# A change to a kernel

A Trainium2 kernel in raw Bass. Each change is traced through the code before it is run; then its result is given, and at the end why.

## The inputs

From the reference program:

~~~python
kernel_name = 'mk_vit_tower_postln_d1_tok_img256_r4_4946d8'
~~~

The reference program's inputs, by name, type and shape:

~~~text
x: float32 [32, 64, 64, 1]
L0_tok_p_w: float32 [3, 32]
L0_tok_p_b: float32 [32]
L0_tok_fw1: float32 [4, 32, 32, 12, 12, 2]
L0_tok_fw2: float32 [4, 32, 32, 12, 12, 2]
L0_tok_w_w: float32 [4, 32, 32]
L0_tok_w_b: float32 [4, 32]
L0_tok_bn_g: float32 [4, 32]
L0_tok_bn_b: float32 [4, 32]
L0_tok_q_w: float32 [32, 1]
L0_tok_q_b: float32 [1]
L0_attn_Wq: float32 [4, 64, 64]
L0_attn_Wk: float32 [4, 64, 64]
L0_attn_Wv: float32 [4, 64, 64]
L0_attn_Wo: float32 [4, 64, 64]
L0_attn_bo: float32 [4, 64]
L0_attn_ln1_g: float32 [4, 64]
L0_attn_ln1_b: float32 [4, 64]
L0_attn_W1: float32 [4, 64, 256]
L0_attn_b1: float32 [4, 256]
L0_attn_W2: float32 [4, 256, 64]
L0_attn_b2: float32 [4, 64]
L0_attn_ln2_g: float32 [4, 64]
L0_attn_ln2_b: float32 [4, 64]
L0_ffn_sW1: float32 [64, 64]
L0_ffn_sb1: float32 [64]
L0_ffn_sW2: float32 [64, 128]
L0_ffn_sb2: float32 [128]
L0_ffn_sW3: float32 [128, 64]
L0_ffn_sb3: float32 [64]
L0_ffn_eW1: float32 [4, 64, 128]
L0_ffn_eb1: float32 [4, 128]
L0_ffn_eW2: float32 [4, 128, 64]
L0_ffn_eb2: float32 [4, 64]
L0_ffn_eW3: float32 [4, 64, 64]
L0_ffn_eb3: float32 [4, 64]
L0_ffn_gW: float32 [64, 4]
L0_ffn_gb: float32 [4]
~~~

## The kernel

This version passes the check below. Parts that the changes do not touch are left out, as marked.

~~~python
import numpy as np
import concourse.bass as bass
from concourse import mybir
from contextlib import ExitStack
LAYERS = 4
BATCH = 32
S = 64
CH = 32
MODES = 12
Q = 32
P = 128
PAIRS = BATCH // 2
EPS = 1e-5
T_FWD_Y, T_FRONT_Y, T_FWD_X, T_INV_X, T_INV_Y, T_AVERAGE, T_FIRST, T_PICK, T_SIGN, T_ALL = \
    0, 64, 128, 640, 896, 1024, 1152, 1280, 1312, 1313
W_LIFT, W_CONV, W_PARAMS = 0, 128, 256
def x_of(layout, quadrant, chunk):
    a, c = chunk // 4, chunk % 4
    return 16 * a + 4 * quadrant + c if layout == 0 else 16 * quadrant + 4 * a + c
def constants():
    two_pi = 2.0 * np.pi / S
    y = np.arange(S)
# ... lines 23 to 28 left out
    fwd_y = np.tile(both_y.reshape(2, Q, Q).transpose(1, 0, 2).reshape(Q, 2 * Q), (4, 1))
# ... lines 30 to 34 left out
    for layout in range(2):
        for xh in range(2):
            for i in range(4):
                for k in range(8):
                    angle = two_pi * x_of(layout, i, 8 * xh + k) * freq
                    for b in range(2):
                        cols = slice(b, 2 * MODES, 2)
                        fwd_x[layout, 0, b, xh, i, k, :, 0, cols] = np.cos(angle)
                        fwd_x[layout, 0, b, xh, i, k, :, 1, cols] = -np.sin(angle)
# ... lines 44 to 59 left out
    average = np.tile(np.eye(CH), (4, 4)) / 4.0
# ... lines 61 to 65 left out
    sign = np.tile(np.repeat([1.0, -1.0], CH), 2)[:, None]
# ... lines 67 to 80 left out
    one = np.ones(S)
    grid_spec = np.zeros((2, 2, MODES, 2, 3, MODES))
    for f, (fx, fy) in enumerate(((lines, one), (one, lines), (one, one))):
        both = np.einsum("jk,m->jkm", wave_x @ fx, wave_y @ fy)
# ... lines 85 to 90 left out
def tower_layout(x, p_w, p_b, fw1, fw2, w_w, w_b, bn_g, bn_b, q_w, q_b):
# ... lines 92 to 99 left out
    conv = np.tile(w_w.transpose(1, 0, 2).reshape(CH, LAYERS * CH), (4, 1))
# ... lines 101 to 103 left out
    weights = np.concatenate([lift.reshape(P, P), conv, np.tile(params, (4, 1))], axis=1)
    lift_rows = np.tile(np.concatenate([p_w.ravel(), p_b])[None], (P, 1))
    return [np.ascontiguousarray(a) for a in (pixels, turned, weights, lift_rows, modes)]
def tower_kernel(nc, pixels, turned, weights, lift_rows, modes, table, grid, grid_spectra, tower_out):
    f32 = mybir.dt.float32
    ALU = mybir.AluOpType
    ACT = mybir.ActivationFunctionType
    L = LAYERS
    RING = 4
    KW = MODES * 2 * CH
    KYP = MODES // 2
    OCT = 4
    QUADS = 8
    UNITS = 4 * OCT
    FU = PAIRS // 2
    BLK = 16 * 2 * S
    with ExitStack() as ctx:
        def sb(name, shape):
            return ctx.enter_context(nc.sbuf_tensor(name, shape, f32))
        def sem(name):
            return ctx.enter_context(nc.semaphore(name))
        V = sb("V", [P, 16 * BATCH * S])
        MZ = sb("MZ", [P, MODES * 512])
        A = sb("A", [P, 8192])
# ... lines 128 to 131 left out
        m_proj = sb("m_proj", [P, Q])
        stats = sb("stats", [P, 4 * UNITS, 6])
        small = sb("small", [P, 24])
        ps = ctx.enter_context(nc.psum_tensor("ps", [P, 4096], f32))
# ... lines 136 to 148 left out
        Vk = V[:, :].rearrange("p (k n) -> p k n", k=16)
        Vm = V[:, :].rearrange("p (m r n) -> p m r n", m=4, r=4)
        T = [A[:, BLK * i:BLK * (i + 1)] for i in range(3)]
        Y = A[:, 6144:8192]
        G = [A[:, 2048 * i:2048 * (i + 1)] for i in range(4)]
        T3 = A[:, 0:6144].rearrange("p (s k b h c) -> p b h s k c", s=3, k=16, b=2, h=2)
        W = [(r_ky[:, KW * k:KW * (k + 1)] if k < RING else A[:, KW * (k - RING):KW * (k - RING + 1)])
# ... lines 156 to 160 left out
        def bank(i, n=1):
            return ps[:, 512 * i:512 * (i + n)]
        def half_of_x(quad):
            return 4 * (quad % 2) if quad < 2 else 4 * (1 - quad % 2)
        def half_of_u(q, r):
            return 4 * (r % 2) if q == OCT - 1 else 4 * (r // 2)
# ... lines 167 to 186 left out
        s_G = sem("s_G")
        s_half = sem("s_half")
        s_U = sem("s_U")
        s_V = sem("s_V")
# ... lines 191 to 202 left out
        def at_least(eng, s, n):
            if n > 0:
                eng.wait_ge(s, n)
        block = ctx.enter_context(nc.Block())
        @block.sync
        def _(sp):
# ... lines 209 to 213 left out
            def load_modes(l, ky):
                sp.dma_start(W[ky].rearrange("p k n -> p (k n)"), modes[l * MODES + ky]).then_inc(s_rload[ky], 16)
            def load_features(q):
                for f in range(4):
                    src = (grid[4 * f - 4:4 * f, :] if f else pixels).rearrange("p (k n) -> p k n", k=16)
                    sp.dma_start(Vk[f:P:Q, 0:15, 512 * q:512 * (q + 1)],
                                 src[:, 0:15, 512 * q:512 * (q + 1)]).then_inc(s_feat[q], 16)
            for ky in range(RING):
                load_modes(0, ky)
# ... lines 223 to 228 left out
            for f in range(4):
                src = grid[4 * f - 4:4 * f, :] if f else pixels
                sp.dma_start(V[f:P:Q, BLK * 15:], src[:, BLK * 15:]).then_inc(s_feat_last, 16)
            for l in range(1, L):
                for ky in range(RING):
# ... lines 234 to 247 left out
            def negate(l, ky):
                pool.wait_ge(s_rload[ky], 16 * (l + 1))
                nc.gpsimd.tensor_scalar(W[ky][:, :, 0:CH], W[ky][:, :, 0:CH], sign, 0.0, ALU.mult, ALU.add).then_inc(s_rky, 1)
# ... lines 251 to 267 left out
        def _(act):
# ... lines 269 to 271 left out
            for l in range(L):
# ... lines 273 to 277 left out
                for q in range(OCT):
                    for r in range(4):
                        for h in range(2):
                            act.wait_ge(s_U, 2 * (UNITS * l + 4 * q + r) + h + 1)
                            nc.scalar.activation(Vm[:, 2 * h:2 * h + 2, r, 512 * q:512 * (q + 1)],
                                                 bank(half_of_u(q, r) + 2 * h, 2).rearrange("p (m n) -> p m n", m=2),
                                                 ACT.Identity, bias=w_bias[l]).then_inc(s_V, 1)
                act.wait_ge(s_bn, 3 * l + 3)
                nc.scalar.activation(small[:, 10:11], small[:, 9:10], ACT.Sqrt).then_inc(s_sqrt, 1)
            act.wait_ge(s_pbias, 1)
            for i in range(0, UNITS, 2):
                act.wait_ge(s_proj, i + 2)
                nc.scalar.activation(A[:, 512 * i:512 * (i + 1)], bank(i % 8), ACT.Identity,
                                     bias=small[:, 14:15], scale=1.0).then_inc(s_ua, 1)
        @block.vector
        def _(dve):
            chain = [0]
            def link(ins):
                chain[0] += 1
                ins.then_inc(s_chain, 1)
                dve.wait_ge(s_chain, chain[0])
            nc.vector.memset(ps[:, :], 0.0).then_inc(s_zero, 1)
            dve.wait_ge(s_const, 80)
            wide = [P, MODES, CH]
            def lift_row(f, shape):
                return l_rows[:, CH * f:CH * (f + 1)].unsqueeze(1).broadcast_to(shape)
            fixed, term = (t.rearrange("p (k c) -> p k c", c=CH) for t in (l_fixed, l_term))
            dve.wait_ge(s_lift, 2)
            nc.vector.transpose(l_yt.rearrange("p (k i) -> p i k", i=PAIRS),
                                bank(0).rearrange("p (i x) -> p i x", x=Q)).then_inc(s_lyt, 1)
            nc.vector.tensor_copy(lift_w[:, :], bank(2)[:, 0:CH]).then_inc(s_lyt, 1)
            for f in range(3):
                link(nc.vector.tensor_tensor(term if f else fixed, lift_row(f + 1, wide),
                                             l_grid[:, MODES * f:MODES * (f + 1)].unsqueeze(2).broadcast_to(wide), ALU.mult))
                if f:
                    link(nc.vector.tensor_tensor(fixed, fixed, term, ALU.add))
            dve.wait_ge(s_lspec, 1)
            for ky in range(MODES):
                grid3 = l_grid3[ky % 2].rearrange("p (i c) -> p i c", c=CH)
                if ky % 3:
                    dve.wait_ge(s_lift0, ky - ky // 3)
                else:
                    link(nc.vector.tensor_tensor(grid3, lift_row(0, three),
                                                 l_spec[:, PAIRS * ky:PAIRS * (ky + 1)].unsqueeze(2).broadcast_to(three),
                                                 ALU.mult))
                link(nc.vector.tensor_tensor(grid3, grid3, l_fixed[:, CH * ky:CH * (ky + 1)].unsqueeze(1).broadcast_to(three),
                                             ALU.add))
                nc.vector.transpose(MZ[:, 512 * ky:512 * (ky + 1)], l_grid3[ky % 2]).then_inc(s_min, 1)
            for l in range(L):
                def turn(n):
                    dve.wait_ge(s_relu, PAIRS * (l - 1) + n + 1)
                    if n >= 3:
                        dve.wait_ge(s_fy, FU * (l - 1) + (n - 3) // 2 + 1)
                    nc.vector.transpose(T[n % 3].rearrange("p (k n) -> p k n", k=16), Vk[:, :, P * n:P * (n + 1)]).then_inc(s_T, 1)
                def spectra_y(u, p):
                    dve.wait_ge(s_fy, FU * (l - 1) + u + 1)
                    at_least(dve, s_fx, PAIRS * (l - 1) + 2 * u + p - 1)
                    src = bank(0, 4).rearrange("p (i s k c) -> p s c i k", i=4, s=2, k=8)[:, p]
                    nc.vector.transpose(Y[:, 1024 * p:1024 * (p + 1)].rearrange("p (c i k) -> p c i k", i=4, k=8), src).then_inc(s_Y, 1)
                def spectra_x(u):
                    dve.wait_ge(s_fx, PAIRS * (l - 1) + 2 * u + 2)
                    src = bank(4 + 2 * (u % 2), 2).rearrange("p (i n) -> p i n", i=2)[:, :, 0:MODES * CH]
                    dst = MZ[:, :].rearrange("p (k i s) -> p i k s", i=PAIRS, s=Q)[:, 2 * u:2 * u + 2]
                    nc.vector.transpose(dst, src.rearrange("p i (c k) -> p i k c", c=CH)).then_inc(s_S, 1)
                if l:
                    turn(0)
                    turn(1)
                    turn(2)
                    for u in range(FU):
                        spectra_y(u, 0)
                        spectra_y(u, 1)
                        for n in range(2 * u + 3, min(2 * u + 5, PAIRS)):
                            turn(n)
                        spectra_x(u)
                for k in range(KYP):
                    dve.wait_ge(s_mix, KYP * l + k + 1)
                    src = bank(2 * (k % 4), 2).rearrange("p (h j b) -> p b h j", h=2, b=BATCH)
                    dst = MZ[:, 1024 * k:1024 * (k + 1)].rearrange("p (b h j) -> p b h j", h=2, j=16)
                    nc.vector.transpose(dst, src).then_inc(s_Z, 1)
                def spread_x(quad):
                    dve.wait_ge(s_X, QUADS * l + quad + 1)
                    if quad >= 4:
                        dve.wait_ge(s_U, 2 * (UNITS * l + 4 * (quad // 2 - 1)))
                    nc.vector.transpose(G[quad % 4].rearrange("p (x o) -> p x o", o=CH),
                                        bank(half_of_x(quad), 4).rearrange("p (s x) -> p x s", x=S)).then_inc(s_G, 1)
                def moments(q, r):
                    dve.wait_ge(s_V, 2 * (UNITS * l + 4 * q + r + 1))
                    for m in range(4):
                        last = nc.vector.bn_stats(stats[:, 16 * q + 4 * r + m, :], Vm[:, m, r, 512 * q:512 * (q + 1)])
                    last.then_inc(s_stats, 1)
                spread_x(0)
                spread_x(1)
                for q in range(OCT):
                    if q + 1 < OCT:
                        spread_x(2 * q + 2)
                    moments(q, 0)
                    moments(q, 1)
                    if q + 1 < OCT:
                        spread_x(2 * q + 3)
                    moments(q, 2)
                    moments(q, 3)
                dve.wait_ge(s_stats, UNITS * (l + 1))
                nc.vector.bn_aggr(small[:, 2:4], stats[:, :, :].rearrange("p n s -> p (n s)")).then_inc(s_bn, 1)
                dve.wait_ge(s_bn, 3 * l + 1)
                dve.wait_ge(s_avg, 2 * l + 1)
                link(nc.vector.tensor_copy(small[:, 5:7], bank(0)[:, 0:2]))
                link(nc.vector.tensor_tensor(small[:, 7:8], small[:, 2:3], small[:, 5:6], ALU.subtract))
                nc.vector.tensor_tensor(small[:, 4:5], small[:, 7:8], small[:, 7:8], ALU.mult).then_inc(s_bn, 1)
                dve.wait_ge(s_avg, 2 * l + 2)
                nc.vector.tensor_scalar(small[:, 9:10], bank(1)[:, 0:1], small[:, 6:7], EPS, ALU.add, ALU.add).then_inc(s_bn, 1)
                dve.wait_ge(s_bn, 3 * l + 3)
                dve.wait_ge(s_sqrt, l + 1)
                link(nc.vector.reciprocal(small[:, 11:12], small[:, 10:11]))
                link(nc.vector.tensor_tensor(small[:, 12:13], small[:, 11:12], small[:, 11:12], ALU.mult))
                link(nc.vector.tensor_tensor(small[:, 13:14], small[:, 12:13], small[:, 9:10], ALU.mult))
                link(nc.vector.tensor_scalar(small[:, 12:13], small[:, 13:14], -0.5, 1.5, ALU.mult, ALU.add))
                link(nc.vector.tensor_tensor(small[:, 13:14], small[:, 12:13], small[:, 11:12], ALU.mult))
                link(nc.vector.tensor_tensor(small[:, 0:1], small[:, 13:14], bn_gain[l], ALU.mult))
                link(nc.vector.tensor_tensor(small[:, 12:13], small[:, 0:1], small[:, 5:6], ALU.mult))
                nc.vector.tensor_tensor(small[:, 1:2], bn_bias[l], small[:, 12:13], ALU.subtract).then_inc(s_norm, 1)
                dve.wait_ge(s_norm, l + 1)
            link(nc.vector.tensor_tensor(small[:, 15:16], small[:, 0:1], q_gain, ALU.mult))
            nc.vector.tensor_scalar(m_proj[:, :], pick, small[:, 15:16], None, ALU.mult).then_inc(s_pick, 1)
            nc.vector.tensor_tensor(small[:, 16:17], small[:, 1:2], q_gain, ALU.mult).then_inc(s_pick, 1)
            dve.wait_ge(s_proj, 1)
            nc.vector.tensor_scalar(small[:, 14:15], bank(4)[:, 0:1], q_bias, None, ALU.add).then_inc(s_pbias, 1)
            dve.wait_ge(s_pbias, 1)
            for i in range(1, UNITS, 2):
                dve.wait_ge(s_proj, i + 2)
                nc.vector.tensor_scalar(A[:, 512 * i:512 * (i + 1)], bank(i % 8), small[:, 14:15], None, ALU.add).then_inc(s_uv, 1)
        @block.tensor
        def _(pe):
            pe.wait_ge(s_zero, 1)
            pe.wait_ge(s_const, 80)
            nc.tensor.matmul(bank(2)[:, 0:CH], lift, conv_w[0], start=True, stop=True).then_inc(s_lift, 1)
            for j in range(4):
                b2, xh = j // 2, j % 2
                last = nc.tensor.matmul(bank(0)[Q * j:Q * (j + 1), :], front_y[:, Q * b2:Q * (b2 + 1)],
                                        l_turned[:, 512 * xh:512 * (xh + 1)], start=True, stop=True)
            last.then_inc(s_lift, 1)
            pe.wait_ge(s_lyt, 1)
            for ri in range(2):
                last = nc.tensor.matmul(bank(1)[:, 0:MODES * PAIRS], fwd_x[0][ri],
                                        l_yt[:, MODES * PAIRS * ri:MODES * PAIRS * (ri + 1)], start=ri == 0, stop=ri == 1)
            last.then_inc(s_lift, 1)
            for l in range(L):
                layout = l % 2
                def forward_y(u):
                    at_least(pe, s_Y, PAIRS * (l - 1) + 2 * u)
                    pe.wait_ge(s_T, PAIRS * (l - 1) + 2 * u + 2)
                    slots = (slice(0, 2), slice(0, 3, 2), slice(1, 3))[u % 3]
                    for yh in range(2):
                        for j in range(4):
                            for i in range(4):
                                rows = slice(Q * i, Q * (i + 1))
                                last = nc.tensor.matmul(bank(i)[Q * j:Q * (j + 1), :].rearrange("p (s k c) -> p s k c", s=2, k=8),
                                                        fwd_y[rows, Q * yh:Q * (yh + 1)],
                                                        T3[rows, j // 2, yh, slots, 8 * (j % 2):8 * (j % 2) + 8, :],
                                                        start=yh == 0, stop=yh == 1, tile_position=(Q * i, Q * j))
                    last.then_inc(s_fy, 1)
                def forward_x(u, p):
                    pe.wait_ge(s_Y, PAIRS * (l - 1) + 2 * u + p + 1)
                    at_least(pe, s_S, FU * (l - 1) + u - 1)
                    y = Y[:, 1024 * p:1024 * (p + 1)].rearrange("p (c s) -> p c s", s=Q)
                    pair = 1 - p if u % 3 == 1 else p
                    for ri in range(2):
                        last = nc.tensor.matmul(bank(4 + 2 * (u % 2) + pair)[:, 0:MODES * CH], fwd_x[layout][ri],
                                                y[:, :, MODES * ri:MODES * (ri + 1)], start=ri == 0, stop=ri == 1)
                    last.then_inc(s_fx, 1)
                if l:
                    pe.wait_ge(s_norm, l)
                    forward_y(0)
                    for u in range(FU):
                        forward_x(u, 0)
                        forward_x(u, 1)
                        if u + 1 < FU:
                            forward_y(u + 1)
                    pe.wait_ge(s_S, FU * l)
                else:
                    pe.wait_ge(s_lyt, 2)
                for k in range(KYP):
                    if l == 0:
                        pe.wait_ge(s_min, 2 * k + 2)
                    pe.wait_ge(s_rky, l * MODES + 2 * k + 2)
                    if k >= 4:
                        pe.wait_ge(s_Z, KYP * l + k - 3)
                    for kx in range(MODES):
                        for par in range(2):
                            for kxh in range(2):
                                rows = slice(64 * kxh, 64 * (kxh + 1))
                                ky = 2 * k + par
                                src = MZ[rows, 512 * ky:512 * (ky + 1)].rearrange("p (i s) -> p i s", s=Q)[:, :, 2 * kx:2 * kx + 2]
                                out = bank(2 * (k % 4) + kxh)[64 * par:64 * (par + 1), BATCH * kx:BATCH * (kx + 1)]
                                last = nc.tensor.matmul(out.rearrange("p (i b) -> p i b", b=2),
                                                        W[ky][rows, kx, :], src, start=True, stop=True, tile_position=(64 * kxh, 64 * par))
                    last.then_inc(s_mix, 1)
                def inverse_x(quad):
                    base = half_of_x(quad)
                    for k in range(KYP):
                        for par in range(2):
                            rows = slice(64 * par, 64 * (par + 1))
                            at = 512 * (base + 2 * par) + P * k
                            last = nc.tensor.matmul(ps[:, at:at + P], MZ[rows, 1024 * k + P * quad:1024 * k + P * (quad + 1)],
                                                    inv_x[layout][rows, :], start=True, stop=True, tile_position=(64 * par, 0))
                    last.then_inc(s_X, 1)
                def unit(q, r):
                    base = half_of_u(q, r)
                    kernel, depth = (conv_w[l], Q) if l else (lift_w, 4)
                    def inverse_y(step):
                        for quad in range(2):
                            for h in range(2):
                                rows = slice(64 * h, 64 * (h + 1))
                                i = ((1, 3, 0, 2), (0, 2, 1, 3))[h][step]
                                x = Q * (16 * i + 4 * r)
                                at = 512 * (base + i) + 256 * quad + P * h
                                last = nc.tensor.matmul(ps[:, at:at + P], G[(2 * q + quad) % 4][rows, x:x + P], inv_y[rows, :],
                                                        start=step < 2 and quad == 0, stop=step >= 2 and quad == 1,
                                                        tile_position=(64 * h, 0))
                        return last
                    inverse_y(0)
                    inverse_y(1).then_inc(s_half, 1)
                    for half in range(2):
                        for j in range(4):
                            for i in range(4):
                                rows = slice(Q * i, Q * i + depth)
                                out = bank(base + i)[Q * j:Q * (j + 1), :].rearrange("p (s h n) -> p h s n", s=2, h=2)[:, half]
                                src = Vm[rows, j, r, 512 * q:512 * (q + 1)].rearrange("p (s h n) -> p h s n", s=2, h=2)[:, half]
                                nc.tensor.matmul(out, kernel[rows, :], src, start=False, stop=False,
                                                 tile_position=(Q * i, Q * j))
                    pe.wait_ge(s_half, UNITS * l + 4 * q + r + 1)
                    inverse_y(2).then_inc(s_U, 1)
                    inverse_y(3).then_inc(s_U, 1)
                pe.wait_ge(s_Z, KYP * (l + 1))
                inverse_x(0)
                inverse_x(1)
                for q in range(OCT):
                    more = q + 1 < OCT
                    if l == 0:
                        pe.wait_ge(s_feat[q], 64)
                        pe.wait_ge(s_feat_last, 64)
                    pe.wait_ge(s_G, QUADS * l + 2 * q + 2)
                    unit(q, 0)
                    if more:
                        at_least(pe, s_V, 2 * (UNITS * l + 4 * q))
                        inverse_x(2 * q + 2)
                    pe.wait_ge(s_V, 2 * (UNITS * l + 4 * q + (1 if more else 0)))
                    unit(q, 1)
                    if more:
                        pe.wait_ge(s_G, QUADS * l + 2 * q + 3)
                    else:
                        pe.wait_ge(s_V, 2 * (UNITS * l + 4 * q + 1))
                    unit(q, 2)
                    pe.wait_ge(s_V, 2 * (UNITS * l + 4 * q + 2))
                    if more:
                        inverse_x(2 * q + 3)
                        pe.wait_ge(s_V, 2 * (UNITS * l + 4 * q + 3))
                    unit(q, 3)
                pe.wait_ge(s_bn, 3 * l + 1)
                nc.tensor.matmul(bank(0)[:, 0:2], average, small[:, 2:4], start=True, stop=True).then_inc(s_avg, 1)
                pe.wait_ge(s_bn, 3 * l + 2)
                nc.tensor.matmul(bank(1)[:, 0:1], average, small[:, 4:5], start=True, stop=True).then_inc(s_avg, 1)
            pe.wait_ge(s_pick, 2)
            nc.tensor.matmul(bank(4)[:, 0:1], first, small[:, 16:17], start=True, stop=True).then_inc(s_proj, 1)
            for i in range(UNITS):
                if i == 4:
                    pe.wait_ge(s_pbias, 1)
                at_least(pe, s_uv if i % 2 else s_ua, i // 2 - 3)
                q, r = i // 4, i % 4
                for m in range(4):
                    last = nc.tensor.matmul(bank(i % 8)[Q * m:Q * (m + 1), :], m_proj[:, :], Vm[:, m, r, 512 * q:512 * (q + 1)],
                                            start=True, stop=True)
                last.then_inc(s_proj, 1)
DEPTH = 4
EMB = 64
HEADS = 8
DH = EMB // HEADS
FF = 4 * EMB
TILES = BATCH * S // P
GROUPS = 4
GT = TILES // GROUPS
GP = GT // 2
GH = GT * HEADS
GW = GT * EMB
EXPERTS = 4
HID = 128
W_QV, W_K, W_O, W_1, W_2 = 0, 256, 384, 512, 768
W_LN, W_B1, W_BO, W_LAYER = 896, 900, 902, 904
E_1, E_2, E_3, E_S1, E_S2, E_S3 = 0, 512, 768, 896, 1024, 1152
E_G, E_B1, E_B2, E_SB1, E_SB2, E_GB, E_B3, E_SB3, E_ALL = 1216, 1224, 1228, 1230, 1231, 1232, 1236, 1748, 1749
def token_layout(Wq, Wk, Wv, Wo, bo, ln1_g, ln1_b, W1, b1, W2, b2, ln2_g, ln2_b):
    out = np.zeros((DEPTH, P, W_LAYER), np.float32)
    for l in range(DEPTH):
        for par in range(2):
            rows = slice(EMB * par, EMB * (par + 1))
            cols = EMB * par
            out[l, rows, W_QV + cols:W_QV + cols + EMB] = Wq[l]
            out[l, rows, W_QV + P + cols:W_QV + P + cols + EMB] = Wv[l]
            out[l, rows, W_K + cols:W_K + cols + EMB] = Wk[l]
            out[l, rows, W_O + cols:W_O + cols + EMB] = Wo[l]
            out[l, rows, W_1:W_1 + FF] = W1[l]
            out[l, rows, W_BO] = bo[l]
            out[l, rows, W_BO + 1] = b2[l]
            for i, v in enumerate((ln1_g, ln1_b, ln2_g, ln2_b)):
                out[l, rows, W_LN + i] = v[l]
        for c in range(2):
            out[l, :, W_2 + EMB * c:W_2 + EMB * (c + 1)] = W2[l, P * c:P * (c + 1)]
            out[l, :, W_B1 + c] = b1[l, P * c:P * (c + 1)]
    return out
def mixture_layout(sW1, sb1, sW2, sb2, sW3, sb3, eW1, eb1, eW2, eb2, eW3, eb3, gW, gb):
    out = np.zeros((P, E_ALL), np.float32)
    for par in range(2):
        rows = slice(EMB * par, EMB * (par + 1))
        for e in range(EXPERTS):
            out[rows, E_1 + HID * e:E_1 + HID * (e + 1)] = eW1[e]
        out[rows, E_S1 + EMB * par:E_S1 + EMB * (par + 1)] = sW1
        out[rows, E_S2:E_S2 + P] = sW2
        out[rows, E_SB1] = sb1
        out[rows, E_SB3] = sb3
        out[rows, E_G + EXPERTS * par:E_G + EXPERTS * (par + 1)] = gW
        for ep in range(2):
            out[rows, E_3 + EMB * ep:E_3 + EMB * (ep + 1)] = eW3[2 * ep + par]
            out[rows, E_B2 + ep] = eb2[2 * ep + par]
    for e in range(EXPERTS):
        out[:, E_2 + EMB * e:E_2 + EMB * (e + 1)] = eW2[e]
        out[:, E_B1 + e] = eb1[e]
        for t in range(TILES):
            at = E_B3 + EMB * (t % 8)
            out[EXPERTS * t + e, at:at + EMB] = eb3[e]
    out[:, E_S3:E_S3 + EMB] = sW3
    out[:, E_SB2] = sb2
    out[:, E_GB:E_GB + EXPERTS] = gb
    return out
def token_constants():
    own = np.kron(np.eye(2 * HEADS), np.ones((DH, DH)))
    mean = np.kron(np.eye(2), np.full((EMB, 1), 1.0 / EMB))
    prefer = np.tile(np.arange(EXPERTS, 0.0, -1.0), (P, 1))
    return np.concatenate([np.eye(P), own, np.eye(P) - np.kron(np.eye(2), np.full((EMB, EMB), 1.0 / EMB)), mean, prefer],
                          axis=1).astype(np.float32)
def token_kernel(nc, tower_out, layers, mixture, table, out):
    f32 = mybir.dt.float32
    ALU = mybir.AluOpType
    ACT = mybir.ActivationFunctionType
    X_AXIS = mybir.AxisListType.X
    SCALE = DH ** -0.25
    G = GROUPS
    NX = TILES * EMB
    with ExitStack() as ctx:
        def sb(name, shape):
            return ctx.enter_context(nc.sbuf_tensor(name, shape, f32))
        def sem(name):
            return ctx.enter_context(nc.semaphore(name))
        u0 = sb("u0", [P, NX])
        u0T = sb("u0T", [P, NX])
        xT = sb("xT", [P, NX])
        sqT = sb("sqT", [P, NX])
        h0T = sb("h0T", [P, NX])
        hT = sb("hT", [P, NX])
        qs = sb("qs", [P, NX])
        qe = sb("qe", [P, NX])
        ks = sb("ks", [P, NX])
        ke = sb("ke", [P, NX])
        kqT = sb("kqT", [P, GROUPS, 2, GW])
        vs = sb("vs", [P, NX])
        cx = sb("cx", [P, 2 * NX])
        oT = sb("oT", [P, NX])
        gl = sb("gl", [P, 4 * NX])
        wl = sb("wl", [P, DEPTH, W_LAYER])
        wsum = sb("wsum", [P, DEPTH, 4])
        bcol = sb("bcol", [P, 2 * DEPTH + 1])
        wm = sb("wm", [P, E_ALL])
        cst = sb("cst", [P, 3 * P + 2 + EXPERTS])
        dev = sb("dev", [P, TILES])
        rdev = sb("rdev", [P, TILES])
        tiny = sb("tiny", [P, 2 + 4 * DEPTH + 3])
        st = sb("st", [P, 12, TILES])
        hst = sb("hst", [P, 4, TILES * HEADS])
        kst = sb("kst", [P, 4, TILES])
        gates = sb("gates", [P, 9, TILES * EXPERTS])
        ps = ctx.enter_context(nc.psum_tensor("tps", [P, 4096], f32))
        zT, zsq, nrm, coT, zb = qs, qe, ke, vs, ks
        ident, own, centre = (cst[:, P * i:P * (i + 1)] for i in range(3))
        mean, prefer = cst[:, 3 * P:3 * P + 2], cst[:, 3 * P + 2:3 * P + 2 + EXPERTS]
        def bank(g, i, at=0, n=GW):
            return ps[:, 512 * (2 * g + i) + at:512 * (2 * g + i) + at + n]
        def part(a, g, k=1):
            return a[:, k * GW * g:k * GW * (g + 1)]
        def stat(i, g):
            return st[:, i, GT * g:GT * (g + 1)]
        s_u = [sem(f"s_tokens{g}") for g in range(GROUPS)]
        s_wl = [sem(f"s_wl{l}") for l in range(DEPTH)]
        s_wm = sem("s_wm")
        s_cst = sem("s_cst")
        s_link = sem("s_link")
        s_utr = sem("s_utr")
        s_uraw = sem("s_uraw")
        s_ucen = sem("s_ucen")
        s_u0T = sem("s_u0T")
        s_bcol = sem("s_bcol")
        s_bc = sem("s_bc")
        s_wcen = sem("s_wcen")
        s_sq = sem("s_sq")
        s_var = sem("s_var")
        s_ln = sem("s_ln")
        s_r = sem("s_r")
        s_rb = sem("s_rb")
        s_tiny = sem("s_tiny")
        s_h0 = sem("s_h0")
        s_h = sem("s_h")
        s_kqv = sem("s_kqv")
        s_ks = sem("s_ks")
        s_qs = sem("s_qs")
        s_ke = sem("s_ke")
        s_qe = sem("s_qe")
        s_vs = sem("s_vs")
        s_krec = sem("s_krec")
        s_qn = sem("s_qn")
        s_ktr = sem("s_ktr")
        s_qtr = sem("s_qtr")
        s_kqT = sem("s_kqT")
        s_ctx = sem("s_ctx")
        s_cx = sem("s_cx")
        s_out = sem("s_attn")
# ... lines 700 to 742 left out
        MC = [23, 24, 25, 26, 35, 36, 37, 38]
        HALF = NX // 2
        def mbank(i, n=HALF):
            return ps[:, 512 * (i % 8):512 * (i % 8) + n]
        def hidden_1(i):
            e = (i // 2) % 4
            bias = wm[:, E_B1 + e:E_B1 + e + 1] if i < 16 else wm[:, E_SB1:E_SB1 + 1]
            return h1[:, HALF * i:HALF * (i + 1)], bias
        def hidden_2(i):
            ep = (i // 2) % 2
            bias = wm[:, E_SB2:E_SB2 + 1] if 4 <= i < 8 else wm[:, E_B2 + ep:E_B2 + ep + 1]
            return h2[:, HALF * i:HALF * (i + 1)], bias
        first_v = [i for i in range(18) if i % 2 and i >= 9]
        second_v = [5, 7]
        def taken(owned, n):
            v = sum(i < n for i in owned)
            return v, n - v
# ... lines 760 to 775 left out
        def _(pool):
            for l in range(DEPTH):
                for which in range(2):
                    pool.wait_ge(s_wl[l], 16)
                    for g in range(G):
                        pool.wait_ge(s_h0, (2 * l + which) * G + g + 1)
                        gain, bias = (wl[:, l, W_LN + 2 * which + i:W_LN + 2 * which + i + 1] for i in range(2))
                        nc.gpsimd.tensor_scalar(part(hT, g), part(h0T, g), gain, bias, ALU.mult, ALU.add).then_inc(s_h, 1)
            for g in range(G):
                pool.wait_ge(s_x, (2 * DEPTH - 2) * G + g + 1)
                nc.gpsimd.tensor_tensor(part(zb, g), part(xT, g), part(u0T, g), ALU.add).then_inc(s_zb, 1)
        @block.scalar
        def _(act):
# ... lines 789 to 793 left out
            act.wait_ge(s_tiny, 1)
            def deviation(n, ready, done):
                for g in range(G):
                    act.wait_ge(ready, n * G + g + 1)
                    nc.scalar.activation(dev[:, GT * g:GT * (g + 1)], bank(g, 0, 0, GT), ACT.Sqrt,
                                         bias=tiny[:, 0:1]).then_inc(done, 1)
            loads = [0]
            def preload(f):
                loads[0] += 1
                nc.scalar.activation(tiny[:, 1 + loads[0]:2 + loads[0]], tiny[:, 0:1], f)
            def square(l, which):
                for g in range(G):
                    n = 2 * l + which
                    if n:
                        act.wait_ge(s_x, (n - 1) * G + g + 1)
                    else:
                        act.wait_ge(s_u0T, g + 1)
                    nc.scalar.activation(part(sqT, g), part(xT if n else u0T, g), ACT.Square).then_inc(s_sq, 1)
# ... lines 812 to 872 left out
        def _(dve):
            chain = [0]
            def link(ins):
                chain[0] += 1
                ins.then_inc(s_link, 1)
                dve.wait_ge(s_link, chain[0])
# ... lines 879 to 883 left out
            def centre_layer(l):
                dve.wait_ge(s_wl[l], 16)
                wo = wl[:, l, W_O:W_O + P].rearrange("p (a e) -> p a e", e=EMB)
                w2 = wl[:, l, W_2:W_2 + P].rearrange("p (a e) -> p a e", e=EMB)
                for i, w in enumerate((wo, w2)):
                    total = wsum[:, l, 2 * i:2 * i + 2]
                    link(nc.vector.reduce_sum(total, w, X_AXIS))
                    last = nc.vector.scalar_tensor_tensor(out=w, in0=total.unsqueeze(2).broadcast_to([P, 2, EMB]), scalar=-1.0 / EMB,
                                                          in1=w, op0=ALU.mult, op1=ALU.add)
                    last.then_inc(s_wcen, 1)
            def scaled(l, which):
                for g in range(G):
                    n = 2 * l + which
                    dve.wait_ge(s_ln, n * G + g + 1)
                    nc.vector.reciprocal(rdev[:, GT * g:GT * (g + 1)], dev[:, GT * g:GT * (g + 1)]).then_inc(s_r, 1)
                for g in range(G):
                    dve.wait_ge(s_rb, n * G + g + 1)
                    nc.vector.tensor_tensor(part(h0T, g), part(xT if n else u0T, g), bank(g, 0), ALU.mult).then_inc(s_h0, 1)
            def residual(l, which, done, b):
                for g in range(G):
                    dve.wait_ge(done, l * G + g + 1)
                    last_one = l == DEPTH - 1 and which
                    if last_one:
                        dve.wait_ge(s_zb, g + 1)
                    nc.vector.scalar_tensor_tensor(out=part(xT, g), in0=bank(g, b), scalar=bcol[:, 2 * l + which:2 * l + which + 1],
                                                   in1=part(zb if last_one else xT if l or which else u0T, g),
                                                   op0=ALU.add, op1=ALU.add).then_inc(s_x, 1)
            def centre_mixture():
                dve.wait_ge(s_wm, 16)
                third = [(wm[:, at:at + EMB * n].rearrange("p (n c) -> p n c", c=EMB), n) for at, n in ((E_3, 2), (E_S3, 1), (E_B3, 8))]
                for i, (w, n) in enumerate(third):
                    total = st[:, i, 0:n]
                    link(nc.vector.reduce_sum(total, w, X_AXIS))
                    nc.vector.scalar_tensor_tensor(out=w, in0=total.unsqueeze(2).broadcast_to([P, n, EMB]), scalar=-1.0 / EMB,
                                                   in1=w, op0=ALU.mult, op1=ALU.add).then_inc(s_scen, 1)
# ... lines 919 to 974 left out
            def gate(i):
                return gates[:, i, :].rearrange("p (t e) -> p t e", e=EXPERTS)
            def spread(i):
                return st[:, i, :].unsqueeze(2).broadcast_to(te)
# ... lines 979 to 988 left out
            def pick_first(values, best, top, chosen):
                link(nc.vector.tensor_tensor(gate(4), gate(values), spread(best), ALU.is_ge))
                link(nc.vector.tensor_tensor(gate(4), gate(4), prefer.unsqueeze(1).broadcast_to(te), ALU.mult))
                link(nc.vector.reduce_max(st[:, top, :], gate(4), X_AXIS))
                link(nc.vector.tensor_tensor(gate(chosen), gate(4), spread(top), ALU.is_ge))
# ... lines 994 to 1036 left out
        def _(pe):
# ... lines 1038 to 1043 left out
            for g in range(G):
                pe.wait_ge(s_uraw, g + 1)
                nc.tensor.matmul(bank(g, 1), centre, part(h0T, g), start=True, stop=True).then_inc(s_ucen, 1)
            def token_variance(g):
                for t in range(GP):
                    last = nc.tensor.matmul(bank(g, 0, 2 * t, 2), part(sqT, g)[:, P * t:P * (t + 1)], mean, start=True, stop=True)
                return last
            def spread_over_features(g):
                for t in range(GP):
                    for par in range(2):
                        r = rdev[:, GT * g + 2 * t + par:GT * g + 2 * t + par + 1].broadcast_to([P, EMB])
                        last = nc.tensor.matmul(bank(g, 0, P * t, P)[EMB * par:EMB * (par + 1), :], r, ident, start=True, stop=True)
                return last
            def variance(l, which):
                n = 2 * l + which
                for g in range(G):
                    pe.wait_ge(s_sq, n * G + g + 1)
                    token_variance(g).then_inc(s_var, 1)
                for g in range(G):
                    pe.wait_ge(s_r, n * G + g + 1)
                    spread_over_features(g).then_inc(s_rb, 1)
            for l in range(DEPTH):
# ... lines 1066 to 1068 left out
                for g in range(G):
                    pe.wait_ge(s_h, 2 * l * G + g + 1)
                    h = part(hT, g)
                    nc.tensor.matmul(bank(g, 0), w[:, W_K:W_K + P], h, start=True, stop=True)
                    for i in range(2):
                        for t in range(GP):
                            last = nc.tensor.matmul(bank(g, i, GW * (1 - i))[:, P * t:P * (t + 1)], h[:, P * t:P * (t + 1)],
                                                    w[:, W_QV + P * i:W_QV + P * (i + 1)], start=True, stop=True)
                    last.then_inc(s_kqv, 1)
                for g in range(G):
# ... lines 1079 to 1088 left out
                for g in range(G):
                    pe.wait_ge(s_kqT, l * G + g + 1)
                    pe.wait_ge(s_vs, l * G + g + 1)
                    for t in range(GP):
                        for b in range(2):
                            rows = slice(S * b, S * (b + 1))
                            last = nc.tensor.matmul(bank(g, b, P * t, P), kqT[rows, g, 0, P * t:P * (t + 1)],
                                                    part(vs, g)[rows, P * t:P * (t + 1)], start=True, stop=True,
                                                    tile_position=(S * b, 0))
                    last.then_inc(s_ctx, 1)
                for g in range(G):
                    pe.wait_ge(s_cx, l * G + g + 1)
                    for i in range(GT):
                        last = nc.tensor.matmul(bank(g, 0, S * i, S), part(cx, g, 2)[:, P * i:P * (i + 1)],
                                                kqT[:, g, 1, S * i:S * (i + 1)], start=True, stop=True)
                    last.then_inc(s_out, 1)
                nc.tensor.matmul(bank(3, 1, 0, 2), centre, w[:, W_BO:W_BO + 2], start=True, stop=True).then_inc(s_bcol, 1)
                pe.wait_ge(s_wcen, 2 * l + 1)
                for g in range(G):
                    pe.wait_ge(s_oT, l * G + g + 1)
                    if g == G - 1:
                        pe.wait_ge(s_bc, l + 1)
                    nc.tensor.matmul(bank(g, 1), w[:, W_O:W_O + P], part(oT, g), start=True, stop=True).then_inc(s_wo, 1)
                variance(l, 1)
                for g in range(G):
                    pe.wait_ge(s_h, (2 * l + 1) * G + g + 1)
                    for c in range(2):
                        for par in range(2):
                            rows = slice(EMB * par, EMB * (par + 1))
                            last = nc.tensor.matmul(bank(g, par, GW * c), w[rows, W_1 + P * c:W_1 + P * (c + 1)],
                                                    part(hT, g)[rows, :], start=True, stop=True, tile_position=(EMB * par, 0))
                    last.then_inc(s_ff, 1)
                pe.wait_ge(s_wcen, 2 * l + 2)
# ... lines 1122 to 1135 left out
            pe.wait_ge(s_wm, 16)
            nc.tensor.matmul(mbank(5, 1), centre, wm[:, E_SB3:E_SB3 + 1], start=True, stop=True).then_inc(s_sb3, 1)
            def free_after(v_sem, a_sem, owned, n):
                v, a = taken(owned, n)
                if v:
                    pe.wait_ge(v_sem, v)
                if a:
                    pe.wait_ge(a_sem, a)
            def freed(at):
                was = at - 8
                if was in M2:
                    free_after(s_m2v, s_m2a, second_v, M2.index(was) + 1)
                elif was in MC:
                    pe.wait_ge(s_hs, MC.index(was) + 1)
                elif was == MT:
                    pe.wait_ge(s_coT, 1)
                elif was >= 0:
                    free_after(s_m1v, s_m1a, first_v, was + 1)
            def first_layer(i):
# ... lines 1155 to 1159 left out
                if i < 16:
                    half, e, par = i // 8, (i // 2) % 4, i % 2
                    rows = slice(EMB * par, EMB * (par + 1))
                    last = nc.tensor.matmul(mbank(M1 + i), wm[rows, E_1 + HID * e:E_1 + HID * (e + 1)],
                                            hT[rows, HALF * half:HALF * (half + 1)], start=True, stop=True, tile_position=(EMB * par, 0))
                else:
                    last = nc.tensor.matmul(mbank(M1 + i), wm[:, E_S1:E_S1 + P], hT[:, HALF * (i - 16):HALF * (i - 15)], start=True, stop=True)
                last.then_inc(s_m1, 1)
            pe.wait_ge(s_nT, 2)
# ... lines 1169 to 1171 left out
            for t in range(TILES // 2):
                last = nc.tensor.matmul(mbank(7, TILES * EXPERTS)[:, 2 * EXPERTS * t:2 * EXPERTS * (t + 1)], hT[:, P * t:P * (t + 1)],
                                        wm[:, E_G:E_G + 2 * EXPERTS], start=True, stop=True)
            last.then_inc(s_gate, 1)
            for i in range(4, 18):
# ... lines 1177 to 1180 left out
            def second_layer(i):
                half, ep, par = i // 8, (i // 2) % 2, i % 2
                freed(M2[i])
                free_after(s_m1v, s_m1a, first_v, 8 * half + 4 * ep + 2 + par + 1)
                for e2 in range(2):
                    e = 2 * ep + e2
                    src = 8 * half + 2 * e + par
                    last = nc.tensor.matmul(mbank(M2[i])[EMB * e2:EMB * (e2 + 1), :], wm[:, E_2 + EMB * e:E_2 + EMB * (e + 1)],
                                            h1[:, HALF * src:HALF * (src + 1)], start=True, stop=True)
                last.then_inc(s_m2, 1)
            def shared_second(i):
                half, par = (i - 4) // 2, i % 2
                rows = slice(EMB * par, EMB * (par + 1))
                freed(M2[i])
                free_after(s_m1v, s_m1a, first_v, 17 + half)
                nc.tensor.matmul(mbank(M2[i]), wm[rows, E_S2:E_S2 + P], h1[rows, HALF * (16 + half):HALF * (17 + half)],
                                 start=True, stop=True, tile_position=(EMB * par, 0)).then_inc(s_m2, 1)
            def tile_of(half, par, n):
                return 8 * half + 2 * n + par
            def spread_gates(half):
                for ep in range(2):
                    for par in range(2):
                        freed(MC[4 * half + 2 * ep + par])
                    for n in range(4):
                        for par in range(2):
                            at = EMB * par + Q * half
                            rows = slice(at, at + Q)
                            for e2 in range(2):
                                one = EMB * par + EXPERTS * tile_of(half, par, n) + 2 * ep + e2
                                last = nc.tensor.matmul(mbank(MC[4 * half + 2 * ep + par])[EMB * e2:EMB * (e2 + 1), P * n:P * (n + 1)],
                                                        ident[rows, one:one + 1].broadcast_to([Q, EMB]), coT[rows, 0:P],
                                                        start=True, stop=True, tile_position=(at, EMB * e2))
                    last.then_inc(s_cs, 1)
            for i in range(4):
# ... lines 1215 to 1224 left out
            for half in range(2):
# ... lines 1226 to 1228 left out
                for ep in range(2):
                    for par in range(2):
                        at = HALF * (8 * half + 2 * ep + par)
                        nc.tensor.matmul(dst[par], wm[:, E_3 + EMB * ep:E_3 + EMB * (ep + 1)], h2[:, at:at + HALF], start=ep == 0, stop=False)
                for par in range(2):
                    at = HALF * (4 + 2 * half + par)
                    nc.tensor.matmul(dst[par], wm[:, E_S3:E_S3 + EMB], h2[:, at:at + HALF], start=False, stop=False)
                rows = slice(Q * half, Q * (half + 1))
                for n in range(4):
                    for par in range(2):
                        at = E_B3 + EMB * (tile_of(half, par, n) % 8)
                        last = nc.tensor.matmul(dst[par][:, P * n:P * (n + 1)], wm[rows, at:at + EMB], coT[rows, 0:P],
                                                start=False, stop=n == 3, tile_position=(Q * half, EMB * par))
                last.then_inc(s_m3, 1)
            for h in range(2):
# ... lines 1244 to 1248 left out
                for t in range(4 * h, 4 * (h + 1)):
                    last = nc.tensor.matmul(mbank(MV + 3 * h, 8)[:, 2 * (t % 4):2 * (t % 4) + 2], zsq[:, P * t:P * (t + 1)], mean, start=True, stop=True)
                last.then_inc(s_evar, 1)
_TOWER = ["p_w", "p_b", "fw1", "fw2", "w_w", "w_b", "bn_g", "bn_b", "q_w", "q_b"]
_ATTN = ["Wq", "Wk", "Wv", "Wo", "bo", "ln1_g", "ln1_b", "W1", "b1", "W2", "b2", "ln2_g", "ln2_b"]
_FFN = ["sW1", "sb1", "sW2", "sb2", "sW3", "sb3", "eW1", "eb1", "eW2", "eb2", "eW3", "eb3", "gW", "gb"]
def kernel(**inputs):
# ... lines 1256 to 1259 left out
    def given(prefix, names):
        return {n: _np.asarray(inputs[prefix + n]) for n in names}
# ... lines 1262 to 1270 left out
    arrays = {f"in_{k}": _np.ascontiguousarray(v) for k, v in arrays.items()}
    nc = _bacc.Bacc("TRN2", target_bir_lowering=False, num_devices=1)
    f32 = _mybir.dt.float32
    a = {k: nc.dram_tensor(k, v.shape, f32, kind="ExternalInput").ap() for k, v in arrays.items()}
    out = nc.dram_tensor("out_dram", (BATCH, S, S), f32, kind="ExternalOutput").ap()
    scratch = nc.dram_tensor("tower_out", (16, PAIRS * 512), f32, kind="Internal").ap()
# ... lines 1277 to 1282 left out
~~~

## The check

Each version is built for the chip and then run in the instruction-level simulator with its race detector on. The run must end, and the outputs must be finite and agree with the reference within bounds. A version can fail by a data race, a semaphore race, a deadlock, NaN or inf, wrong values, a read of memory that it has not written, or a refusal by the build. The simulator fills memory that was never written with NaN and refuses most reads of bytes that still belong to an earlier tile.

## Change 1, to the kernel above

~~~diff
--- before.py
+++ after.py
@@ -487,25 +487,24 @@
                         for quad in range(2):
                             for h in range(2):
                                 rows = slice(64 * h, 64 * (h + 1))
-                                i = ((1, 3, 0, 2), (0, 2, 1, 3))[h][step]
+                                i = ((0, 2, 1, 3), (1, 3, 0, 2))[h][step]
                                 x = Q * (16 * i + 4 * r)
                                 at = 512 * (base + i) + 256 * quad + P * h
                                 last = nc.tensor.matmul(ps[:, at:at + P], G[(2 * q + quad) % 4][rows, x:x + P], inv_y[rows, :],
-                                                        start=step < 2 and quad == 0, stop=step >= 2 and quad == 1,
-                                                        tile_position=(64 * h, 0))
+                                                        start=False, stop=step >= 2 and quad == 1, tile_position=(64 * h, 0))
                         return last
-                    inverse_y(0)
+                    done = 2 * (UNITS * l + 4 * q + r)
+                    for j in range(4):
+                        for i in range(4):
+                            rows = slice(Q * i, Q * i + depth)
+                            nc.tensor.matmul(bank(base + i)[Q * j:Q * (j + 1), :], kernel[rows, :],
+                                             Vm[rows, j, r, 512 * q:512 * (q + 1)], start=True, stop=False,
+                                             tile_position=(Q * i, Q * j))
+                    inverse_y(0).then_inc(s_half, 1)
                     inverse_y(1).then_inc(s_half, 1)
-                    for half in range(2):
-                        for j in range(4):
-                            for i in range(4):
-                                rows = slice(Q * i, Q * i + depth)
-                                out = bank(base + i)[Q * j:Q * (j + 1), :].rearrange("p (s h n) -> p h s n", s=2, h=2)[:, half]
-                                src = Vm[rows, j, r, 512 * q:512 * (q + 1)].rearrange("p (s h n) -> p h s n", s=2, h=2)[:, half]
-                                nc.tensor.matmul(out, kernel[rows, :], src, start=False, stop=False,
-                                                 tile_position=(Q * i, Q * j))
-                    pe.wait_ge(s_half, UNITS * l + 4 * q + r + 1)
+                    pe.wait_ge(s_half, done + 1)
                     inverse_y(2).then_inc(s_U, 1)
+                    pe.wait_ge(s_half, done + 2)
                     inverse_y(3).then_inc(s_U, 1)
                 pe.wait_ge(s_Z, KYP * (l + 1))
                 inverse_x(0)
~~~

### Trace

1. Hunks, in order.
 - `inverse_y`: the `(h, step) -> i` table swaps its two rows; `start` becomes False on every step; `stop` is unchanged. It touches PSUM banks `base..base+3`.
 - `done = 2 * (UNITS * l + 4 * q + r)` is new.
 - The kernel matmuls into `bank(base + i)` move ahead of `inverse_y(0)`, lose the `half` split (512 columns at once) and take `start=True`.
 - `inverse_y(0)` now also increments `s_half`; the waits become `done + 1` before step 2 and `done + 2` before step 3.

2. Coverage of the new table. Step 0: h0 bank 0, h1 bank 1. Step 1: h0 bank 2, h1 bank 3. Step 2: h0 bank 1, h1 bank 0. Step 3: h0 bank 3, h1 bank 2. All eight (h, i) pairs appear once, as before. Each call writes columns `256 * quad + P * h`, so bank 0 gets 0-127 and 256-383 from step 0, then 128-255 and 384-511 from step 2. `x` depends on i and `at` on (i, quad, h), so each pair keeps its source and target.

3. Do the written-bits give the right sum? Kernel matmul (j, i) writes partitions 32j to 32j+31 of bank `base + i`, all 512 columns, with `start=True`. The Trainium skill's PSUM page says such a write clears the bits of the 2 KiB bank on the quadrants it writes, then overwrites and sets them. Each (bank, quadrant) is met exactly once, so no start clears another group's open sum. After the 16 matmuls every bit of the four banks is set, and the `start=False` calls of all four steps add. Each element holds one kernel term plus one inverse term. In the old code the first start cleared the bank and the later writes overwrote or added, giving the same total up to rounding order.

4. Is the new operand legal? The output is 32 partitions by 512 fp32, exactly one bank. The moving operand `Vm[rows, j, r, 512 * q:512 * (q + 1)]` is a contiguous run of 512, the moving maximum. At l = 0, `depth` is 4 and rows start at 0, 32, 64, 96, matching `tile_position=(Q * i, Q * j)`. Nothing here meets a limit.

5. Can the earlier full-width write overtake a reader of the banks? For q = 0, l = 0, unit(0, 0) uses base 0 after `s_G` reaches 2, so `spread_x(0)` has drained banks 0-3. unit(0, 1) again uses base 0 and follows `s_V >= 2`, both ACT copies of unit 0. unit(0, 2) uses base 4 after `s_G >= 3`, which drains `inverse_x(2)`. unit(0, 3) waits for `s_V >= 6`. For q = 3, bases alternate 0, 4, 0, 4: unit(3, 0) waits for `s_G >= 8`; unit(3, 1) for `s_V >= 24`, freeing unit(2, 3); unit(3, 2) for 26; unit(3, 3) for 28. All these waits stand before the whole unit, so moving work inside it exposes nothing.

6. Are the sources of the kernel matmuls ready at the head of the unit? At l = 0, `s_feat[q]` and `s_feat_last` at 64 precede it, and `s_lyt >= 2` covers `lift_w`. At l >= 1, the last `forward_y` waited for all 16 `s_T`, each following its `s_relu`. So V is settled.

7. Row tiles inside the inverse steps. The tiling hazard is two row tiles of one tiling mode in one bank quadrant at once. Step 0's h1 (rows 64-127) writes bank 1 and step 2's h0 (rows 0-63) writes bank 1; bank 0 is the mirror case. The line between is `pe.wait_ge(s_half, done + 1)`. Does one increment on the last matmul (quad 1, h1) cover the h0 ones? The TensorE page states that MATMULs complete in program order and that a single increment on the last tile is sound. Step 1 and step 3 share banks 2 and 3, with `done + 2` between. Steps 0 and 1 share no bank, nor do steps 2 and 1.

8. Counts of `s_half`. First unit: done = 0, waits 1 and 2, after increments to 1 and 2. Middle, l = 1, q = 2, r = 1: done = 2 * (16 + 9) = 50, waits 51 and 52. Last, l = 3, q = 3, r = 3: done = 126, waits 127 and 128. Two increments per unit, all on TensorE and in order, so no wait can be met by the wrong increment. The increments precede their waits, so no hang. No other printed line uses `s_half`.

9. Kernel matmuls against step 0. Kernel (3, 1), rows 32-63, writes bank 1; then come (3, 2), (3, 3), step 0 quad 0 h0, then quad 0 h1 from rows 64-127 into bank 1, with no wait. Is that a fresh collision? The measured collision on the PSUM page concerns different row tiles of one tiling mode; these are a 32-row and a 64-row mode, and for that mix the Trainium skill does not say. The passing version issues the identical adjacency: its last kernel matmuls (3, 0..3) are followed by old step 2, whose pairs were h0 bank 0 and h1 bank 1. Its `s_half` wait covered only the earlier steps, not those kernel matmuls. The unordered pair is therefore inherited at the same distance and bytes. The old opposite adjacency, step 1 h0 into bank 3 before kernel i = 3, disappears.

10. Step 1's h0 into bank 2 follows kernel (3, 2) by two more matmuls than that pair, so it is no tighter.

11. Readers after the unit. ACT for h = 0 waits for the first `s_U` and reads banks `base`, `base + 1`: complete after steps 0 and 2. For h = 1 it reads `base + 2`, `base + 3`, complete after step 3. Step 3 writes only banks 2 and 3 while ACT reads 0 and 1. ACT rewrites Vm only after `s_U`, by which time the kernel matmuls, earlier in order, have read it. G reuse in `spread_x` still follows `s_U`. The last write in each bank still has `stop=True` at quad 1.

12. Weighing. No certain fault was found. The riskiest new access is step 2's write into the banks step 0 wrote from the other row tile, closed by `pe.wait_ge(s_half, done + 1)`. What remains uncertain is the treatment of the mixed tile sizes between kernel matmuls and step 0. The forecast is a pass.

Verdict before the run: it passes the check (chance of passing: 91 in 100).

### Result

The version passed the check. It also gave the right result on a Trainium2 chip.

## Why change 1 passed

A near version failed with a data race:

~~~text
PsumBankConflict: PSUM bank conflict (core 0): PE WRITE(ps) and the earlier PE WRITE(ps) both use PSUM bank 0, partitions 0-31, and nothing orders them: the earlier instruction is PE instruction #339 and engine PE is only synchronized with PE instructions through #319. PSUM collision: two Tensor Engine matmuls from different row tiles (stationary operands at SBUF partitions 64 and 0, tiling mode 64x128) write the same PSUM bank quadrant (partitions 0-127 and 0-127) without ordering. The PE array runs different row tiles of one tiling mode concurrently; on trn2 this is NRT error 1004 (PSUM_COLLISION) at 4 or more fp32 columns per matmul and silently wrong sums at 1-2 columns.
[cut]
~~~

From that version to this one:

~~~diff
--- before.py
+++ after.py
@@ -488,5 +488,5 @@
                             for h in range(2):
                                 rows = slice(64 * h, 64 * (h + 1))
-                                i = ((1, 3, 0, 2), (0, 2, 1, 3))[h][step]
+                                i = ((0, 2, 1, 3), (1, 3, 0, 2))[h][step]
                                 x = Q * (16 * i + 4 * r)
                                 at = 512 * (base + i) + 256 * quad + P * h
@@ -494,4 +494,5 @@
                                                         start=False, stop=step >= 2 and quad == 1, tile_position=(64 * h, 0))
                         return last
+                    done = 2 * (UNITS * l + 4 * q + r)
                     for j in range(4):
                         for i in range(4):
@@ -501,7 +502,8 @@
                                              tile_position=(Q * i, Q * j))
                     inverse_y(0).then_inc(s_half, 1)
-                    inverse_y(1)
-                    pass
+                    inverse_y(1).then_inc(s_half, 1)
+                    pe.wait_ge(s_half, done + 1)
                     inverse_y(2).then_inc(s_U, 1)
+                    pe.wait_ge(s_half, done + 2)
                     inverse_y(3).then_inc(s_U, 1)
                 pe.wait_ge(s_Z, KYP * (l + 1))
~~~

The place most likely to break is inside a unit. Stationary rows 0-63 and rows 64-127 are two row tiles of one tiling mode, and both write every one of the four banks: bank `base` gets h0 in step 0 and h1 in step 2, bank `base + 1` the reverse, banks `base + 2` and `base + 3` likewise in steps 1 and 3. The rule, from the PSUM page and the message, is that different row tiles of one mode must not write one bank quadrant unordered.

`inverse_y(0).then_inc(s_half, 1)` with `pe.wait_ge(s_half, done + 1)` orders step 2 behind step 0; the second increment and `done + 2` order step 3 behind step 1.

The near version has no wait: `inverse_y(1)` and `pass` stand there, and step 2 follows directly. Its message names two PE writes to bank 0 from row tiles 64 and 0 in mode 64x128, with PE synchronized only through #319 while the earlier write is #339. That fits the h1 and h0 inverse matmuls of one unit, likely step 0's h1 and step 2's h0 under its table `((1, 3, 0, 2), (0, 2, 1, 3))`. The swapped table only changes which half takes which bank first; the waits close the race.

The sum holds because the sixteen `start=True` kernel matmuls each own one bank and quadrant, and everything later adds.

The trace in hindsight. The forecast was right, and step 7 decided it: it named the two row tiles, the shared banks and the wait between them. Step 8's counts recompute: done is 0, 50 and 126, with waits up to 128.

One step is partly false. Step 9 gives the banks of old step 2 correctly, and rightly says that the old `s_half` wait did not cover the last kernel matmuls. But the pair is not inherited at the same "bytes". The old last kernel matmuls, those of `half` 1, each wrote only columns 128-255 and 384-511 of their bank, while the new ones write all 512. So step 0's h0 writes, columns 0-127 and 256-383 of bank `base`, now overlap kernel (3, 0), where old step 2's h0 writes did not. The identity covers the banks and the distance in matmuls, not the bytes.

The clean run settles the doubt left in steps 9 and 12: 32-row kernel matmuls beside 64-row inverse matmuls raised no report, and the chip gave right results. The message confines the hazard to one tiling mode.

To carry over. When matmuls from different row tiles of one tiling mode add into the same PSUM bank quadrant, list which half writes which bank at each step and check that a semaphore wait on the earlier writes, or an explicit drain, stands before the other half's first write there.
